# A change to a kernel

A Trainium2 kernel in raw Bass. Each change is traced through the code before it is run; then its result is given, and at the end why.

## The inputs

From the reference program:

~~~python
kernel_name = 'mk_conv_seq_d1_conv_nhwc512_ba675f'
_drawn_inputs = setup_inputs
def setup_inputs(seed: int = 0):
    np.random.seed(seed)
    _w = jnp.asarray
    def _rec_inputs():
        import jax
        import jax.numpy as jnp
        _gk = jax.random.key(seed)
        x = 7.22e-05 + 1 * jax.random.normal(jax.random.fold_in(_gk, 1), (16, 32, 32, 512), jnp.float32)
        return x
    x = _rec_inputs()
    def _L0_conv_setup():
        import jax, jax.numpy as jnp
        import numpy as np
        GROUPS = 32
        EPS = 1e-05
        HEAD_DIM = 64
        def group_norm(x, gamma, beta):
            B, L, C = x.shape
            g = x.reshape(B, L, GROUPS, C // GROUPS)
            mean = g.mean(axis=(1, 3), keepdims=True)
            var = g.var(axis=(1, 3), keepdims=True)
            g = (g - mean) * jax.lax.rsqrt(var + EPS)
            return g.reshape(B, L, C) * gamma + beta
        key = jax.random.key(seed)
        ks = jax.random.split(key, 4)
        B, H, W, C = (16, 32, 32, 512)
        x = jax.random.normal(ks[0], (B, H, W, C), dtype=jnp.float32)
        timesteps = jax.random.randint(ks[1], (B,), 0, 1000)
        gamma = jnp.ones((C,), jnp.float32)
        beta = jnp.zeros((C,), jnp.float32)
        w_qkv = jax.random.normal(ks[2], (C, 3 * C), dtype=jnp.float32) * (1.0 / np.sqrt(C))
        b_qkv = jnp.zeros((3 * C,), jnp.float32)
        w_out = jax.random.normal(ks[3], (C, C), dtype=jnp.float32) * (1.0 / np.sqrt(C))
        b_out = jnp.zeros((C,), jnp.float32)
        return {'x': x, 'timesteps': timesteps, 'gamma': gamma, 'beta': beta, 'w_qkv': w_qkv, 'b_qkv': b_qkv, 'w_out': w_out, 'b_out': b_out}
    _L0_conv_all = _L0_conv_setup()
    _L0_conv_in = {k: v for k, v in _L0_conv_all.items() if k in ('timesteps', 'gamma', 'beta', 'w_qkv', 'b_qkv', 'w_out', 'b_out', )}
    del _L0_conv_all
    return {
        "x": x,
        "L0_conv_timesteps": _L0_conv_in["timesteps"],
        "L0_conv_gamma": _L0_conv_in["gamma"],
        "L0_conv_beta": _L0_conv_in["beta"],
        "L0_conv_w_qkv": _L0_conv_in["w_qkv"],
        "L0_conv_b_qkv": _L0_conv_in["b_qkv"],
        "L0_conv_w_out": _L0_conv_in["w_out"],
        "L0_conv_b_out": _L0_conv_in["b_out"],
    }
def setup_inputs(seed=0):
    import zlib
    import numpy as np
    out = dict(_drawn_inputs(seed))
    spreads = {'L0_conv_gamma': (1.0, 0.2),
     'L0_conv_beta': (0.0, 0.1),
     'L0_conv_b_qkv': (0.0, 0.1),
     'L0_conv_b_out': (0.0, 0.1)}
    factors = {}
    for name, (base, spread) in spreads.items():
        noise = np.random.default_rng([zlib.crc32(name.encode()), seed]).standard_normal(out[name].shape)
        drawn = base * np.exp(spread * noise) if base else spread * noise
        out[name] = jnp.asarray(drawn.astype(out[name].dtype))
    for name, factor in factors.items():
        out[name] = (out[name] * factor).astype(out[name].dtype)
    return out
~~~

## The kernel

This version passes the check below. Parts that the changes do not touch are left out, as marked.

~~~python
from contextlib import ExitStack
import concourse.bass as bass
from concourse import mybir
F32 = mybir.dt.float32
F32R = mybir.dt.float32r
ALU = mybir.AluOpType
ACT = mybir.ActivationFunctionType
AX_X = mybir.AxisListType.X
P = 128
BATCH, HH, WW, C = 16, 32, 32, 512
L = HH * WW
D = 64
NH = C // D
NPAIR = NH // 2
CT = C // P
TT = L // P
HALF = 512
NHALF = L // HALF
GROUPS = 32
GC = C // GROUPS
EPS = 1e-5
SCALE = 1.0 / 8.0
STEPS = NH * TT
LAG = 2
NSLOT = 4
NRES = 4
QK_ORDER = [(1, 0), (1, 1), (0, 0), (0, 1)]
QK_ITEMS = len(QK_ORDER)
PV_COST, PART_COST = 0.9, 0.86
COST = {"x": 0.5, "group_mean": 0.1, "group_var": 0.1, "qk": 0.86, "v": 3.5, "max": 0.2, "max_row": 0.2,
        "denominator": 1.8, "reciprocal_row": 0.2, "out": 3.5}
READ = {"x": 0.8, "group_mean": 0.3, "group_var": 0.3, "qk": 3.5, "v": 1.5, "max": 0.8, "max_row": 0.4,
        "denominator": 0.4, "reciprocal_row": 0.4, "out": 0.8}
NO_BANK = ("qk_part", "statistics", "scale", "normalize")
def of_next(job):
    kind, n = job[0], job[1]
    return kind in ("qk", "qk_part") and (n == 0 or job[1:4] in EARLY) or kind in ("max", "max_row") and n < 2
EARLY = [(1, *QK_ORDER[0])]
def whole_qk(job):
    return [("qk_part", *job, ct) for ct in range(CT - 1)] + [("qk", *job)]
def schedule(prepare_next):
    ahead = [[] for _ in range(STEPS + 1)]
    behind = [[] for _ in range(STEPS + 1)]
    def project(jobs, start):
        for i, job in enumerate(jobs):
            entries = whole_qk(job)
            behind[start + 2 * i] += entries[:2]
            behind[start + 2 * i + 1] += entries[2:]
    def maxima(h, steps):
        for qt, s in enumerate(steps):
            ahead[s].append(("max", h, qt, 0))
            behind[s].insert(0, ("max", h, qt, 1))
    def qk_jobs(pair):
        return [(pair, *item) for item in QK_ORDER]
    for pair in range(1, NPAIR):
        jobs = [job for job in qk_jobs(pair) if job not in EARLY]
        project(jobs, 0 if pair == 1 else 16 * pair - 18)
    if prepare_next:
        for tt in range(TT):
            behind[38 + tt].append(("x", tt))
        for i in range(CT):
            behind[38 + TT // 2 + i].append(("statistics", i, 0))
        for i in range(CT):
            behind[38 + TT + i // 2].append(("statistics", i, 1))
        behind[48].append(("group_mean",))
        behind[49].append(("group_var",))
        behind[50].append(("scale",))
        for i in range(CT):
            behind[50 + i // 2].append(("normalize", i))
        project(qk_jobs(0), 52)
        maxima(0, range(59, 64))
    for h in range(2, NH):
        at = 8 * (h - 1) - 2
        maxima(h, range(at, at + 8))
        behind[at + 8].append(("max_row", h))
    for h in range(NH - 1):
        behind[8 * h + 9].append(("denominator", h))
        behind[8 * h + 10].append(("reciprocal_row", h))
    tail = ahead[STEPS]
    if prepare_next:
        max0 = [("max", 0, qt, i) for qt in range(5, TT) for i in range(NHALF)]
        max1 = [("max", 1, qt, i) for qt in range(TT) for i in range(NHALF)]
        tail += [("v", 0), *max0[:2], ("v", 1), ("denominator", NH - 1), *max0[2:4], ("v", 2)]
        tail += [("reciprocal_row", NH - 1), *max0[4:], *whole_qk(EARLY[0]), ("max_row", 0)]
        for tt in range(TT):
            tail += [("out", tt), *max1[2 * tt:2 * tt + 2]]
        tail += [("v", 3), ("max_row", 1)] + [("v", tt) for tt in range(4, TT)]
    else:
        tail += [("denominator", NH - 1), ("reciprocal_row", NH - 1)] + [("out", tt) for tt in range(TT)]
    return ahead, behind
def first_schedule():
    jobs = [("x", tt) for tt in range(TT)] + [("statistics", ct, i) for i in range(NHALF) for ct in range(CT)]
    jobs += [("group_mean",), ("group_var",), ("scale",)] + [("normalize", ct) for ct in range(CT)]
    for item in QK_ORDER:
        jobs += whole_qk((0, *item))
    jobs += [("max", 0, qt, half) for qt in range(TT) for half in range(NHALF)] + [("max_row", 0)]
    for job in EARLY:
        jobs += whole_qk(job)
    jobs += [("max", 1, qt, half) for qt in range(TT) for half in range(NHALF)] + [("max_row", 1)]
    return [jobs + [("v", tt) for tt in range(TT)]], [[]]
class Jobs:
    def __init__(self, schedule):
        self.ahead, self.behind = schedule
        self.bank, self.no, self.total = {}, {}, [0, 0]
        now, free, held = 0.0, [0.0, 0.0], None
        for a, b in zip(self.ahead, self.behind):
            now += PV_COST
            for n, job in enumerate(a + b):
                if n == len(a):
                    now += PV_COST
                part = job[0] == "qk_part"
                whole = ("qk", *job[1:4]) if part else job
                if job[0] in NO_BANK and not part:
                    continue
                if whole not in self.bank:
                    bank = 0 if free[0] <= free[1] else 1
                    if held is not None:
                        bank = 1 - held
                    self.bank[whole], self.no[whole] = bank, self.total[bank]
                    self.total[bank] += 1
                bank = self.bank[whole]
                now = max(now, free[bank]) + (PART_COST if part else COST[job[0]])
                if job[0] in ("qk", "qk_part"):
                    held = bank if part else None
                if not part:
                    free[bank] = now + READ[job[0]]
FIRST = Jobs(first_schedule())
LOOP = Jobs(schedule(True))
LAST = Jobs(schedule(False))
class Body:
    def __init__(self, b, prepares, jobs, loops):
        self.b = b
        self.prepares = prepares
        self.jobs, self.loops = jobs, loops
    def bank(self, job):
        return self.jobs.bank[("qk", *job[1:4]) if job[0] == "qk_part" else job]
    def before(self, bank):
        return 0 if self.loops is None else self.loops * LOOP.total[bank] + FIRST.total[bank]
    def free(self, job):
        return self.before(self.bank(job)) + self.jobs.no[job]
    def done(self, job):
        return self.before(self.bank(job)) + (self.jobs.no[job] + 1)
def build(nc, x, gamma, beta, w_qkv, b_qkv, w_out, b_out, out):
    x_flat = x.rearrange("b h w c -> (b h w c)")
    out_flat = out.rearrange("b h w c -> (b h w c)")
    with ExitStack() as ctx:
        def sb(name, shape, dt=F32):
            return ctx.enter_context(nc.sbuf_tensor(name, shape, dt))
        def ps(name, shape):
            return ctx.enter_context(nc.psum_tensor(name, shape, F32))
        def sem(name):
            return ctx.enter_context(nc.semaphore(name))
        wqkv = sb("wqkv", [P, CT, 3 * C])
        wout = sb("wout", [P, CT, C])
# ... lines 155 to 164 left out
        xn = sb("xn", [P, CT, L])
# ... lines 166 to 174 left out
        mul = sb("mul", [P, CT])
        off = sb("off", [P, CT])
# ... lines 177 to 192 left out
        o_cat = sb("o_cat", [P, NPAIR, L])
        recip_dram = nc.dram_tensor("recip_dram", [2, TT, P], F32, kind="Internal").ap()
        def res(tt):
            return prob[:, (tt % NRES) // 2, (tt % 2) * HALF:(tt % 2 + 1) * HALF]
        scores = ps("scores", [P, 2, L])
        pv = ps("pv", [P, L])
        spare = ps("spare", [P, 2, HALF])
# ... lines 200 to 202 left out
        s_x_load = [sem(f"s_x_load{i}") for i in range(2)]
        s_stat = sem("s_stat")
        s_rstd = sem("s_rstd")
        s_xn = sem("s_xn")
        s_filled = [sem(f"s_filled{i}") for i in range(2)]
        s_taken = [sem(f"s_taken{i}") for i in range(2)]
        s_qk_hi = sem("s_qk_hi")
# ... lines 210 to 225 left out
        s_o_norm = sem("s_o_norm")
# ... lines 227 to 229 left out
        NLOAD = 16 * (2 * CT + 2 + 2 * 2 + 2)
        NCONST = 4
        NSTAT = 7
        NSUM = TT - 1
        first = Body(None, 0, FIRST, None)
        last = Body(BATCH - 1, None, LAST, BATCH - 1)
        def looped(b):
            return Body(b, b + 1, LOOP, b)
        def half(i):
            return slice(i * HALF, (i + 1) * HALF)
        def tile(i):
            return slice(i * P, (i + 1) * P)
        def tokens(dram, start):
            return dram[bass.ds(start, P * C)].rearrange("(p c) -> p c", c=C)
        def image_of(body, job):
            return body.prepares if of_next(job) else body.b
        def last_of_banks(body, jobs):
            return [[job for job in jobs if body.bank(job) == i][-1] for i in range(2)
                    if any(body.bank(job) == i for job in jobs)]
        def qk_hi_value(body, job):
            _, pair, which, i = job
            return image_of(body, job) * (NPAIR * QK_ITEMS) + (QK_ITEMS * pair + QK_ORDER.index((which, i)) + 1)
        def divided_at(s):
            return s // TT - 2 if s % TT == 0 and s >= 2 * TT else None
# ... lines 254 to 256 left out
            def early(value):
                return value if isinstance(value, int) else sp.snap(value)
            def start_of(n, tt):
                return early(n * (L * C) + tt * P * C)
            def load_x(body, tt):
                n = body.prepares
                start = start_of(n, tt)
                if tt >= 2:
                    job = ("x", tt - 2)
                    sp.wait_ge(s_taken[body.bank(job)], body.done(job))
                elif body is not first:
                    sp.wait_ge(s_v_hi, n * TT)
                sp.dma_start(xt[:, tt % 2, :], tokens(x_flat, start)).then_inc(s_x_load[tt % 2], 16)
            def second_hi(body, job):
                _, pair, which, i = job
                slots = slice(2 * pair % NSLOT, 2 * pair % NSLOT + 2)
                sp.wait_ge(s_qk_hi, qk_hi_value(body, job))
                sp.dma_start((q_twin[D:P, slots, half(i)], k_aug[0:D, slots, half(i)])[which].bitcast(F32),
                             (q_twin, k_stack)[which][0:D, slots, half(i)].bitcast(F32)).then_inc(s_second_hi[(which, i) == QK_ORDER[-1]], 16)
            def shift_row(body, job):
                h = job[1]
                sp.wait_ge(s_taken[body.bank(job)], body.done(job))
                sp.dma_start(q_aug[D:D + 1, h % NSLOT, :].bitcast(F32).rearrange("a (t p) -> a t p", p=P),
                             neg_max[:, :].bitcast(F32)
                             ).then_inc(s_shift, 16)
            def recip_rows(body, job):
                h = job[1]
                rows = slice(D * (h % 2), D * (h % 2) + D)
                sp.wait_ge(s_taken[body.bank(job)], body.done(job))
                sp.dma_start(recip_dram[h % 2, :, :], recip_t[:, :]).then_inc(s_recip_row, 16)
                sp.wait_ge(s_recip_row, body.b * (16 * NH) + 16 * (h + 1))
                sp.dma_start(side[rows, :],
                             recip_dram[h % 2, :, :].rearrange("(a t) p -> a (t p)", a=1).broadcast_to([D, L])
                             ).then_inc(s_recip_all[h % 2], 16)
# ... lines 291 to 302 left out
            def store(body, job):
                tt = job[1]
                start = start_of(body.b, tt)
                sp.wait_ge(s_taken[body.bank(job)], body.done(job))
                sp.dma_start(tokens(out_flat, start), res(tt)).then_inc(s_store[tt % NRES], 16)
            def run(body):
                if body is not last:
                    load_x(body, 0)
                    load_x(body, 1)
                for s, (ahead, behind) in enumerate(zip(body.jobs.ahead, body.jobs.behind)):
                    if s == STEPS:
                        for tt in range(NRES):
                            load_res(body, tt)
                    for job in ahead + behind:
                        if job[0] == "x" and job[1] + 2 < TT:
                            load_x(body, job[1] + 2)
                        if job[0] == "qk":
                            second_hi(body, job)
                        if job[0] == "max_row":
                            shift_row(body, job)
                        if job[0] == "reciprocal_row":
                            recip_rows(body, job)
                        if job[0] == "out":
                            store(body, job)
                            if job[1] + NRES < TT:
                                load_res(body, job[1] + NRES)
# ... lines 329 to 346 left out
                sp.wait_ge(s_store[i], BATCH * 32)
        @block.tensor
        def _(pe):
            def project(job, bank, ct):
                pair, which, i = job[1:4]
                return pe.matmul(bank, wqkv[:, ct, which * C + pair * P:which * C + (pair + 1) * P],
                                 xn[:, ct, half(i)], start=(ct == 0), stop=(ct == CT - 1), skip_group_check=True)
            def do(body, job):
                kind = job[0]
                if kind in NO_BANK and kind != "qk_part":
                    return
                if kind == "qk_part":
                    whole = ("qk", *job[1:4])
                    bank = spare[:, body.bank(whole), :]
                    if job[4] == 0:
                        if not (body is first and body.jobs.no[whole] == 0):
                            pe.wait_ge(s_taken[body.bank(whole)], body.free(whole))
                        if job[1] == 0:
                            pe.wait_ge(s_xn, body.prepares * CT + CT)
                    project(whole, bank, job[4])
                    return
                if kind == "qk":
                    project(job, spare[:, body.bank(job), :], CT - 1).then_inc(s_filled[body.bank(job)], 1)
                    return
                bank = spare[:, body.bank(job), :]
                if not (body is first and body.jobs.no[job] == 0):
                    pe.wait_ge(s_taken[body.bank(job)], body.free(job))
                if kind == "x":
                    tt = job[1]
                    pe.wait_ge(s_x_load[tt % 2], body.prepares * (8 * TT) + 16 * (tt // 2 + 1))
                    for ct in range(CT):
                        mm = pe.transpose(bank[:, tile(ct)], xt[:, tt % 2, tile(ct)], ident[:, :])
                elif kind == "group_mean":
                    pe.wait_ge(s_stat, body.prepares * NSTAT + 2)
                    mm = pe.matmul(bank[:, 0:2 * CT], group[:, :], chan[:, :, :].rearrange("p t s -> p (t s)"),
                                   start=True, stop=True)
                elif kind == "group_var":
                    pe.wait_ge(s_stat, body.prepares * NSTAT + 4)
                    mm = pe.matmul(bank[:, 0:CT], group[:, :], dev2[:, :], start=True, stop=True)
                elif kind == "v":
                    for ct in range(CT):
                        mm = pe.matmul(bank, xn[:, ct, tile(job[1])], wqkv[:, ct, 2 * C:3 * C],
                                       start=(ct == 0), stop=(ct == CT - 1))
                elif kind == "max":
                    _, h, qt, i = job
                    if h % 2 == 0 and qt % (TT // 2) == 0 and i == 0:
# ... lines 393 to 396 left out
                        if other:
                            pe.wait_ge(s_taken[body.bank(other[-1])], body.done(other[-1]))
                        count = 16 if late else 16 * (QK_ITEMS - 1)
                        pe.wait_ge(s_second_hi[late], (image_of(body, job) * NPAIR + (h // 2 + 1)) * count)
# ... lines 401 to 412 left out
                elif kind == "reciprocal_row":
                    pe.wait_ge(s_o, body.b * NH + (job[1] + 1))
                    made = ("denominator", job[1])
                    if body.bank(made) != body.bank(job):
                        pe.wait_ge(s_taken[body.bank(made)], body.done(made))
                    mm = pe.transpose(bank[0:TT, 0:P], recip[:, :], ident[:, :])
                elif kind == "out":
                    if job[1] == 0:
                        pe.wait_ge(s_o_norm, body.b * NH + NH)
                    for ct in range(CT):
                        mm = pe.matmul(bank, o_cat[:, ct, tile(job[1])], wout[:, ct, :],
                                       start=(ct == 0), stop=(ct == CT - 1))
                mm.then_inc(s_filled[body.bank(job)], 1)
            def step_scores(b, s):
                h, kt = s // TT, s % TT
                slot = h % NSLOT
                if kt == 0:
                    pe.wait_ge(s_shift, b * (16 * NH) + 16 * (h + 1))
                if s >= 2:
                    pe.wait_ge(s_exp, b * STEPS + (s - 1))
                for i in range(NHALF):
                    pe.matmul(scores[:, s % 2, half(i)], k_stack[:, slot, tile(kt)], q_twin[:, slot, half(i)],
                              start=True, stop=False)
                for i in range(NHALF):
                    mm = pe.matmul(scores[:, s % 2, half(i)], k_aug[:, slot, tile(kt)], q_aug[:, slot, half(i)],
                                   start=False, stop=True)
                mm.then_inc(s_scores, 1)
            def step_pv(b, s):
                h, kt = s // TT, s % TT
                if kt == 0 and h > 0:
                    pe.wait_ge(s_o, b * NH + h)
                v = v_stack[:, kt, h // 2, 2 * (h % 2):2 * (h % 2) + 2, :].rearrange("p a d -> p (a d)")
                pe.wait_ge(s_hi, b * STEPS + (s + 1))
                for i in range(NHALF):
                    pe.matmul(pv[:, half(i)], v, prob_hi[:, s % 2, half(i)], start=(kt == 0), stop=False)
                pe.wait_ge(s_lo, b * STEPS + (s + 1))
                for i in range(NHALF):
                    mm = pe.matmul(pv[:, half(i)], v, prob_lo[:, s % 2, half(i)], start=False,
                                   stop=(kt == TT - 1))
                mm.then_inc(s_pv, 1)
            def run(body):
                for bank in range(2):
                    pe.wait_ge(s_taken[bank], body.before(bank))
                for s, (ahead, behind) in enumerate(zip(body.jobs.ahead, body.jobs.behind)):
                    if s < STEPS:
                        step_scores(body.b, s)
                    if s == STEPS:
                        pe.wait_ge(s_exp, body.b * STEPS + STEPS)
                    for n, job in enumerate(ahead):
                        if s == STEPS and n < LAG:
                            step_pv(body.b, s - LAG + n)
                        do(body, job)
                    if LAG <= s < STEPS:
                        step_pv(body.b, s - LAG)
                    for job in behind:
                        do(body, job)
# ... lines 469 to 471 left out
            for ct in range(CT):
                mm = pe.matmul(pv[:, half(0)], side[:, tile(ct)], wout[:, ct, :],
                               start=(ct == 0), stop=(ct == CT - 1))
            mm.then_inc(s_bias_ps, 1)
            for job in FIRST.ahead[0]:
                do(first, job)
# ... lines 478 to 481 left out
        def _(act):
            def do(body, job):
                kind = job[0]
                if kind in NO_BANK:
                    return
                bank = spare[:, body.bank(job), :]
                taken = s_taken[body.bank(job)]
                if kind in ("x", "qk", "v", "max_row", "reciprocal_row"):
                    act.wait_ge(s_filled[body.bank(job)], body.done(job))
                if kind == "x":
                    act.activation(xn[:, :, tile(job[1])], bank.rearrange("p (t c) -> p t c", t=CT), ACT.Copy
                                   ).then_inc(taken, 1)
                if kind == "qk":
                    _, pair, which, i = job
                    for e in range(2):
                        rows = slice(D * e, D * e + D)
                        hi = act.activation((q_twin, k_stack)[which][0:D, (2 * pair + e) % NSLOT, half(i)],
                                            bank[rows, :], ACT.Identity, bias=bqk[rows, which, pair:pair + 1])
                    hi.then_inc(s_qk_hi, 1)
                if kind == "v":
                    act.activation(v_stack[:, job[1], :, 0::3, :],
                                   bank.rearrange("p (a e d) -> p a e d", e=2, d=D), ACT.Copy).then_inc(s_v_hi, 1)
                if kind == "max_row":
                    h = job[1]
                    if not (body is first and h == 0):
                        act.wait_ge(s_shift, image_of(body, job) * (16 * NH) + 16 * h)
                    act.activation(neg_max[:, :], bank[0:TT, 0:P], ACT.Copy, scale=-1.0).then_inc(taken, 1)
                if kind == "reciprocal_row":
                    if job[1] > 0:
                        act.wait_ge(s_recip_row, body.b * (16 * NH) + 16 * job[1])
                    act.activation(recip_t[:, :], bank[0:TT, 0:P], ACT.Copy).then_inc(taken, 1)
            def step_exp(b, s):
                act.wait_ge(s_scores, b * STEPS + (s + 1))
                if s >= 2:
                    h, kt = (s - 2) // TT, (s - 2) % TT
                    act.wait_ge(s_lo, b * STEPS + (s - 1))
                    act.wait_ge(s_sum, b * (NH * NSUM) + NSUM * h + max(kt, 1))
                act.activation(prob[:, s % 2, :], scores[:, s % 2, :], ACT.Exp, scale=SCALE).then_inc(s_exp, 1)
            def step_hi(b, s):
                act.wait_ge(s_exp, b * STEPS + (s + 1))
                if s >= 2:
                    act.wait_ge(s_pv, b * STEPS + (s - 1))
                act.activation(prob_hi[:, s % 2, :], prob[:, s % 2, :], ACT.Copy).then_inc(s_hi, 1)
            def take_o_low(b, h):
                act.wait_ge(s_pv, b * STEPS + TT * (h + 1))
                if h >= 2:
                    act.wait_ge(s_o_norm, b * NH + (h - 1))
                to, frm = D * (h % 2), D * (1 - h % 2)
                act.activation(side[to:to + D, :], pv[frm:frm + D, :], ACT.Copy).then_inc(s_o_low, 1)
            def run(body):
                for s, (ahead, behind) in enumerate(zip(body.jobs.ahead, body.jobs.behind)):
                    if s < STEPS:
                        step_exp(body.b, s)
                        if s > TT and (s - LAG + 1) % TT == 0:
                            take_o_low(body.b, (s - LAG + 1) // TT - 1)
                        step_hi(body.b, s)
                    else:
                        take_o_low(body.b, NH - 1)
                    for job in ahead + behind:
                        do(body, job)
                if body is not last:
                    for i in range(NRES):
                        act.wait_ge(s_store[i], body.b * 32 + 32)
            act.wait_ge(s_load, NLOAD)
            for job in FIRST.ahead[0]:
                do(first, job)
# ... lines 548 to 551 left out
        def _(dve):
            def do(body, job):
                kind, n = job[0], body.prepares
                if kind not in NO_BANK:
                    bank = spare[:, body.bank(job), :]
                    taken = s_taken[body.bank(job)]
                if kind in ("group_mean", "group_var", "max", "denominator", "out"):
                    dve.wait_ge(s_filled[body.bank(job)], body.done(job))
                if kind == "statistics":
                    _, ct, i = job
# ... lines 562 to 579 left out
                if kind == "group_var":
                    dve.scalar_tensor_tensor(out=gvar[:, :], in0=bank[:, 0:CT], scalar=EPS, in1=grp[:, :, 1],
                                             op0=ALU.add, op1=ALU.add).then_inc(taken, 1)
                if kind == "scale":
                    dve.wait_ge(s_rstd, n + 1)
                    dve.tensor_tensor(mul[:, :], rstd[:, :], gamma_c[:, :], ALU.mult).then_inc(s_stat, 1)
                    dve.wait_ge(s_stat, n * NSTAT + 5)
                    dve.tensor_tensor(moff[:, :], grp[:, :, 0], mul[:, :], ALU.mult).then_inc(s_stat, 1)
                    dve.wait_ge(s_stat, n * NSTAT + 6)
                    dve.tensor_tensor(off[:, :], beta_c[:, :], moff[:, :], ALU.subtract).then_inc(s_stat, 1)
                if kind == "normalize":
                    ct = job[1]
                    if ct == 0:
                        dve.wait_ge(s_stat, n * NSTAT + 7)
                    dve.tensor_scalar(xn[:, ct, :], xn[:, ct, :], mul[:, ct:ct + 1], off[:, ct:ct + 1],
                                      ALU.mult, ALU.add).then_inc(s_xn, 1)
                if kind == "qk":
                    _, pair, which, i = job
                    dve.wait_ge(s_qk_hi, qk_hi_value(body, job))
# ... lines 599 to 627 left out
            def step_lo(b, s):
                dve.wait_ge(s_hi, b * STEPS + (s + 1))
                if s >= 2:
                    dve.wait_ge(s_pv, b * STEPS + (s - 1))
                dve.tensor_tensor(prob_lo[:, s % 2, :], prob[:, s % 2, :], prob_hi[:, s % 2, :], ALU.subtract
                                  ).then_inc(s_lo, 1)
            def add_o(b, h):
                rows = slice(D * (h % 2), D * (h % 2) + D)
                dve.wait_ge(s_o_low, b * NH + (h + 1))
                dve.tensor_tensor(o_cat[rows, h // 2, :], pv[rows, :], side[rows, :], ALU.add).then_inc(s_o, 1)
            def run(body):
                for s, (ahead, behind) in enumerate(zip(body.jobs.ahead, body.jobs.behind)):
                    if s == STEPS:
                        add_o(body.b, NH - 1)
                        for job in ahead:
                            do(body, job)
                        break
                    for job in ahead + behind:
                        if job[0] == "max":
                            do(body, job)
                    if s < STEPS:
                        if s > TT and (s - LAG + 1) % TT == 0:
                            add_o(body.b, (s - LAG + 1) // TT - 1)
                        step_lo(body.b, s)
                    for job in ahead + behind:
                        if job[0] != "max":
                            do(body, job)
            dve.memset(ones[:, :], 1.0).then_inc(s_const, 1)
            dve.memset(k_aug[D:D + 1, :, :].bitcast(F32), 1.0).then_inc(s_const, 1)
            dve.memset(side[:, half(1)], 1.0).then_inc(s_bias, 1)
            dve.wait_ge(s_load, NLOAD)
            dve.wait_ge(s_bias, 1)
# ... lines 660 to 670 left out
        def _(pool):
            def do(body, s, job):
                kind, b = job[0], body.b
                if kind == "group_var":
                    pool.wait_ge(s_taken[body.bank(job)], body.done(job))
                    pool.tensor_tensor(rstd[:, :], gvar[:, :], power[:, :], ALU.pow).then_inc(s_rstd, 1)
                if kind == "reciprocal_row" and job[1] == NH - 1:
                    divide(b, s, NH - 1)
                if kind == "out":
                    tt = job[1]
                    pool.wait_ge(s_res[tt % NRES], b * 32 + 16 * (tt // NRES + 1))
                    pool.tensor_tensor(res(tt), res(tt), bias_all[:, :], ALU.add).then_inc(s_res_bias, 1)
            def divide(b, s, h):
                rows = slice(D * (h % 2), D * (h % 2) + D)
                pool.wait_ge(s_sum, b * (NH * NSUM) + NSUM * (s // TT) + s % TT)
                pool.wait_ge(s_o, b * NH + (h + 1))
                pool.wait_ge(s_recip_all[h % 2], b * (8 * NH) + 16 * (h // 2 + 1))
                pool.tensor_tensor(o_cat[rows, h // 2, :], o_cat[rows, h // 2, :], side[rows, :], ALU.mult
                                   ).then_inc(s_o_norm, 1)
                pool.wait_ge(s_o_norm, b * NH + (h + 1))
            def step_sum(b, s):
                h, kt = s // TT, s % TT
                total = key_sum[:, h % 2, :]
                pool.wait_ge(s_exp, b * STEPS + (s + 1))
                if kt == 1:
                    if h >= 2:
                        pool.wait_ge(s_recip_row, b * (16 * NH) + 16 * (h - 1))
                    pool.tensor_tensor(total, prob[:, 0, :], prob[:, 1, :], ALU.add).then_inc(s_sum, 1)
                else:
                    pool.wait_ge(s_sum, b * (NH * NSUM) + NSUM * h + (kt - 1))
                    pool.tensor_tensor(total, total, prob[:, s % 2, :], ALU.add).then_inc(s_sum, 1)
            def run(body):
                for s, (ahead, behind) in enumerate(zip(body.jobs.ahead, body.jobs.behind)):
                    if s < STEPS and s % TT:
                        step_sum(body.b, s)
                    if divided_at(s) is not None:
                        divide(body.b, s, divided_at(s))
                    for job in ahead + behind:
                        do(body, s, job)
            pool.memset(ident[:, :], 0.0).then_inc(s_build, 1)
            pool.memset(group[:, :], 1.0 / GC).then_inc(s_build, 1)
            pool.memset(power[:, :], -0.5).then_inc(s_build, 1)
            pool.wait_ge(s_build, 3)
            pool.affine_select(out=ident[:, :], in_=ident[:, :], compare_op=ALU.not_equal, fill=1.0, base=0,
                               pattern=[[-1, P]], channel_multiplier=1).then_inc(s_const, 1)
            blocks = group[:, :].rearrange("p (g c) -> p g c", c=GC)
            pool.affine_select(out=blocks, in_=blocks, compare_op=ALU.is_ge, fill=0.0, base=0,
                               pattern=[[-GC, P // GC], [0, GC]], channel_multiplier=1).then_inc(s_build, 1)
            pool.wait_ge(s_build, 4)
            pool.affine_select(out=blocks, in_=blocks, compare_op=ALU.is_ge, fill=0.0, base=GC - 1,
                               pattern=[[GC, P // GC], [0, GC]], channel_multiplier=-1).then_inc(s_const, 1)
            pool.wait_ge(s_bias, 6)
            for job in FIRST.ahead[0]:
                do(first, 0, job)
            with pool.Fori(0, BATCH - 1) as b:
                run(looped(b))
            run(last)
_INS = {"x": "x", "L0_conv_gamma": "gamma", "L0_conv_beta": "beta", "L0_conv_w_qkv": "w_qkv",
        "L0_conv_b_qkv": "b_qkv", "L0_conv_w_out": "w_out", "L0_conv_b_out": "b_out"}
def kernel(**inputs):
# ... lines 731 to 735 left out
    for name, arg in _INS.items():
        a = np.ascontiguousarray(inputs[name])
        arrays[f"in_{arg}"] = a
        args[arg] = nc.dram_tensor(f"in_{arg}", a.shape, mybir.dt.from_np(a.dtype), kind="ExternalInput").ap()
    out = nc.dram_tensor("out_0", (BATCH, HH, WW, C), F32, kind="ExternalOutput").ap()
# ... lines 741 to 744 left out
~~~

## The check

Each version is built for the chip and then run in the instruction-level simulator with its race detector on. The run must end, and the outputs must be finite and agree with the reference within bounds. A version can fail by a data race, a semaphore race, a deadlock, NaN or inf, wrong values, a read of memory that it has not written, or a refusal by the build. The simulator fills memory that was never written with NaN and refuses most reads of bytes that still belong to an earlier tile.

## Change 1, to the kernel above

~~~diff
--- before.py
+++ after.py
@@ -26,101 +26,114 @@
 NRES = 4
 QK_ORDER = [(1, 0), (1, 1), (0, 0), (0, 1)]
 QK_ITEMS = len(QK_ORDER)
-PV_COST, PART_COST = 0.9, 0.86
-COST = {"x": 0.5, "group_mean": 0.1, "group_var": 0.1, "qk": 0.86, "v": 3.5, "max": 0.2, "max_row": 0.2,
-        "denominator": 1.8, "reciprocal_row": 0.2, "out": 3.5}
-READ = {"x": 0.8, "group_mean": 0.3, "group_var": 0.3, "qk": 3.5, "v": 1.5, "max": 0.8, "max_row": 0.4,
+EARLY = [(1, *QK_ORDER[0])]
+BIG = ("qk", "v", "out")
+NO_BANK = ("statistics", "scale", "normalize")
+STEP_COST, PART_COST = 0.9, 0.9
+COST = {"x": 0.5, "group_mean": 0.1, "group_var": 0.1, "max": 0.2, "max_row": 0.2, "denominator": 1.8,
+        "reciprocal_row": 0.2, "qk": PART_COST, "v": PART_COST, "out": PART_COST}
+READ = {"x": 0.8, "group_mean": 0.3, "group_var": 0.3, "qk": 3.3, "v": 1.5, "max": 0.8, "max_row": 0.4,
         "denominator": 0.4, "reciprocal_row": 0.4, "out": 0.8}
-NO_BANK = ("qk_part", "statistics", "scale", "normalize")
 def of_next(job):
     kind, n = job[0], job[1]
-    return kind in ("qk", "qk_part") and (n == 0 or job[1:4] in EARLY) or kind in ("max", "max_row") and n < 2
-EARLY = [(1, *QK_ORDER[0])]
-def whole_qk(job):
-    return [("qk_part", *job, ct) for ct in range(CT - 1)] + [("qk", *job)]
+    return kind == "qk" and (n == 0 or job[1:4] in EARLY) or kind in ("max", "max_row") and n < 2
+def whole(job, inside=()):
+    parts = [("part", job, ct) for ct in range(CT - 1)]
+    return [parts[0], *inside[:1], parts[1], parts[2], *inside[1:], job]
 def schedule(prepare_next):
     ahead = [[] for _ in range(STEPS + 1)]
     behind = [[] for _ in range(STEPS + 1)]
+    second = set()
     def project(jobs, start):
         for i, job in enumerate(jobs):
-            entries = whole_qk(job)
+            entries = whole(job)
             behind[start + 2 * i] += entries[:2]
             behind[start + 2 * i + 1] += entries[2:]
+            second.add(start + 2 * i + 1)
     def maxima(h, steps):
         for qt, s in enumerate(steps):
-            ahead[s].append(("max", h, qt, 0))
-            behind[s].insert(0, ("max", h, qt, 1))
+            job0, job1 = ("max", h, qt, 0), ("max", h, qt, 1)
+            if s in second:
+                behind[s] = [job0, *behind[s], job1]
+            else:
+                ahead[s].append(job0)
+                behind[s].append(job1)
     def qk_jobs(pair):
-        return [(pair, *item) for item in QK_ORDER]
+        return [("qk", pair, *item) for item in QK_ORDER]
     for pair in range(1, NPAIR):
-        jobs = [job for job in qk_jobs(pair) if job not in EARLY]
-        project(jobs, 0 if pair == 1 else 16 * pair - 18)
+        project([job for job in qk_jobs(pair) if job[1:] not in EARLY], 0 if pair == 1 else 16 * pair - 18)
     if prepare_next:
-        for tt in range(TT):
-            behind[38 + tt].append(("x", tt))
-        for i in range(CT):
-            behind[38 + TT // 2 + i].append(("statistics", i, 0))
-        for i in range(CT):
-            behind[38 + TT + i // 2].append(("statistics", i, 1))
-        behind[48].append(("group_mean",))
-        behind[49].append(("group_var",))
-        behind[50].append(("scale",))
-        for i in range(CT):
-            behind[50 + i // 2].append(("normalize", i))
         project(qk_jobs(0), 52)
         maxima(0, range(59, 64))
     for h in range(2, NH):
         at = 8 * (h - 1) - 2
         maxima(h, range(at, at + 8))
         behind[at + 8].append(("max_row", h))
+    if prepare_next:
+        for tt in range(TT):
+            behind[37 + tt].append(("x", tt))
+        for i in range(CT):
+            behind[37 + TT // 2 + i].append(("statistics", i, 0))
+        for i in range(CT):
+            behind[37 + TT + i // 2].append(("statistics", i, 1))
+        behind[47].append(("group_mean",))
+        behind[48].append(("group_var",))
+        behind[49].append(("scale",))
+        for i in range(CT):
+            behind[50 + i // 2].append(("normalize", i))
     for h in range(NH - 1):
         behind[8 * h + 9].append(("denominator", h))
         behind[8 * h + 10].append(("reciprocal_row", h))
     tail = ahead[STEPS]
     if prepare_next:
-        max0 = [("max", 0, qt, i) for qt in range(5, TT) for i in range(NHALF)]
-        max1 = [("max", 1, qt, i) for qt in range(TT) for i in range(NHALF)]
-        tail += [("v", 0), *max0[:2], ("v", 1), ("denominator", NH - 1), *max0[2:4], ("v", 2)]
-        tail += [("reciprocal_row", NH - 1), *max0[4:], *whole_qk(EARLY[0]), ("max_row", 0)]
+        def pair_of_max(h, qt):
+            return [("max", h, qt, i) for i in range(NHALF)]
+        tail += whole(("v", 0)) + whole(("v", 1), pair_of_max(0, 5)) + [("denominator", NH - 1)]
+        tail += whole(("v", 2), pair_of_max(0, 6)) + [("reciprocal_row", NH - 1)]
+        tail += whole(("v", 3), pair_of_max(0, 7)) + whole(("qk", *EARLY[0])) + [("max_row", 0)]
+        tail += whole(("v", 4))
         for tt in range(TT):
-            tail += [("out", tt), *max1[2 * tt:2 * tt + 2]]
-        tail += [("v", 3), ("max_row", 1)] + [("v", tt) for tt in range(4, TT)]
+            tail += whole(("out", tt), pair_of_max(1, tt))
+        tail += [("max_row", 1)]
+        for tt in range(5, TT):
+            tail += whole(("v", tt))
     else:
-        tail += [("denominator", NH - 1), ("reciprocal_row", NH - 1)] + [("out", tt) for tt in range(TT)]
+        tail += [("denominator", NH - 1), ("reciprocal_row", NH - 1)]
+        for tt in range(TT):
+            tail += whole(("out", tt))
     return ahead, behind
 def first_schedule():
     jobs = [("x", tt) for tt in range(TT)] + [("statistics", ct, i) for i in range(NHALF) for ct in range(CT)]
     jobs += [("group_mean",), ("group_var",), ("scale",)] + [("normalize", ct) for ct in range(CT)]
-    for item in QK_ORDER:
-        jobs += whole_qk((0, *item))
-    jobs += [("max", 0, qt, half) for qt in range(TT) for half in range(NHALF)] + [("max_row", 0)]
-    for job in EARLY:
-        jobs += whole_qk(job)
-    jobs += [("max", 1, qt, half) for qt in range(TT) for half in range(NHALF)] + [("max_row", 1)]
-    return [jobs + [("v", tt) for tt in range(TT)]], [[]]
+    for item in [(0, *item) for item in QK_ORDER] + EARLY:
+        jobs += whole(("qk", *item))
+    for h in range(2):
+        for tt in range(TT):
+            inside = [("max", h, tt, i) for i in range(NHALF)]
+            jobs += whole(("v", tt), inside) if h == 0 else inside
+        jobs += [("max_row", h)]
+    return [jobs], [[]]
 class Jobs:
     def __init__(self, schedule):
         self.ahead, self.behind = schedule
         self.bank, self.no, self.total = {}, {}, [0, 0]
         now, free, held = 0.0, [0.0, 0.0], None
         for a, b in zip(self.ahead, self.behind):
-            now += PV_COST
-            for n, job in enumerate(a + b):
+            now += STEP_COST
+            for n, entry in enumerate(a + b):
                 if n == len(a):
-                    now += PV_COST
-                part = job[0] == "qk_part"
-                whole = ("qk", *job[1:4]) if part else job
-                if job[0] in NO_BANK and not part:
+                    now += STEP_COST
+                if entry[0] in NO_BANK:
                     continue
-                if whole not in self.bank:
-                    bank = 0 if free[0] <= free[1] else 1
-                    if held is not None:
-                        bank = 1 - held
-                    self.bank[whole], self.no[whole] = bank, self.total[bank]
+                part = entry[0] == "part"
+                job = entry[1] if part else entry
+                if job not in self.bank:
+                    bank = 1 - held if held is not None else 0 if free[0] <= free[1] else 1
+                    self.bank[job], self.no[job] = bank, self.total[bank]
                     self.total[bank] += 1
-                bank = self.bank[whole]
+                bank = self.bank[job]
                 now = max(now, free[bank]) + (PART_COST if part else COST[job[0]])
-                if job[0] in ("qk", "qk_part"):
+                if job[0] in BIG:
                     held = bank if part else None
                 if not part:
                     free[bank] = now + READ[job[0]]
@@ -133,7 +146,7 @@
         self.prepares = prepares
         self.jobs, self.loops = jobs, loops
     def bank(self, job):
-        return self.jobs.bank[("qk", *job[1:4]) if job[0] == "qk_part" else job]
+        return self.jobs.bank[job[1] if job[0] == "part" else job]
     def before(self, bank):
         return 0 if self.loops is None else self.loops * LOOP.total[bank] + FIRST.total[bank]
     def free(self, job):
@@ -203,7 +216,7 @@
         s_x_load = [sem(f"s_x_load{i}") for i in range(2)]
         s_stat = sem("s_stat")
         s_rstd = sem("s_rstd")
-        s_xn = sem("s_xn")
+        s_xn = [sem(f"s_xn{i}") for i in range(2)]
         s_filled = [sem(f"s_filled{i}") for i in range(2)]
         s_taken = [sem(f"s_taken{i}") for i in range(2)]
         s_qk_hi = sem("s_qk_hi")
@@ -347,30 +360,43 @@
                 sp.wait_ge(s_store[i], BATCH * 32)
         @block.tensor
         def _(pe):
-            def project(job, bank, ct):
-                pair, which, i = job[1:4]
-                return pe.matmul(bank, wqkv[:, ct, which * C + pair * P:which * C + (pair + 1) * P],
-                                 xn[:, ct, half(i)], start=(ct == 0), stop=(ct == CT - 1), skip_group_check=True)
+            def big(body, job, ct):
+                kind, n = job[0], job[1]
+                bank = spare[:, body.bank(job), :]
+                if kind == "qk":
+                    _, pair, which, i = job
+                    stationary = wqkv[:, ct, which * C + pair * P:which * C + (pair + 1) * P]
+                    moving = xn[:, ct, half(i)]
+                elif kind == "v":
+                    stationary, moving = xn[:, ct, tile(n)], wqkv[:, ct, 2 * C:3 * C]
+                else:
+                    stationary, moving = o_cat[:, ct, tile(n)], wout[:, ct, :]
+                mm = pe.matmul(bank, stationary, moving, start=(ct == 0), stop=(ct == CT - 1), skip_group_check=True)
+                if ct == CT - 1:
+                    mm.then_inc(s_filled[body.bank(job)], 1)
+            def wait_free(body, job):
+                if not (body is first and body.jobs.no[job] == 0):
+                    pe.wait_ge(s_taken[body.bank(job)], body.free(job))
             def do(body, job):
                 kind = job[0]
-                if kind in NO_BANK and kind != "qk_part":
+                if kind in NO_BANK:
                     return
-                if kind == "qk_part":
-                    whole = ("qk", *job[1:4])
-                    bank = spare[:, body.bank(whole), :]
-                    if job[4] == 0:
-                        if not (body is first and body.jobs.no[whole] == 0):
-                            pe.wait_ge(s_taken[body.bank(whole)], body.free(whole))
-                        if job[1] == 0:
-                            pe.wait_ge(s_xn, body.prepares * CT + CT)
-                    project(whole, bank, job[4])
+                if kind in BIG:
+                    big(body, job, CT - 1)
                     return
-                if kind == "qk":
-                    project(job, spare[:, body.bank(job), :], CT - 1).then_inc(s_filled[body.bank(job)], 1)
+                if kind == "part":
+                    _, job, ct = job
+                    if ct == 0:
+                        wait_free(body, job)
+                        if job[:2] == ("qk", 0):
+                            for i in range(2):
+                                pe.wait_ge(s_xn[i], body.prepares * (CT // 2) + CT // 2)
+                        if job == ("out", 0):
+                            pe.wait_ge(s_o_norm, body.b * NH + NH)
+                    big(body, job, ct)
                     return
                 bank = spare[:, body.bank(job), :]
-                if not (body is first and body.jobs.no[job] == 0):
-                    pe.wait_ge(s_taken[body.bank(job)], body.free(job))
+                wait_free(body, job)
                 if kind == "x":
                     tt = job[1]
                     pe.wait_ge(s_x_load[tt % 2], body.prepares * (8 * TT) + 16 * (tt // 2 + 1))
@@ -383,10 +409,6 @@
                 elif kind == "group_var":
                     pe.wait_ge(s_stat, body.prepares * NSTAT + 4)
                     mm = pe.matmul(bank[:, 0:CT], group[:, :], dev2[:, :], start=True, stop=True)
-                elif kind == "v":
-                    for ct in range(CT):
-                        mm = pe.matmul(bank, xn[:, ct, tile(job[1])], wqkv[:, ct, 2 * C:3 * C],
-                                       start=(ct == 0), stop=(ct == CT - 1))
                 elif kind == "max":
                     _, h, qt, i = job
                     if h % 2 == 0 and qt % (TT // 2) == 0 and i == 0:
@@ -416,12 +438,6 @@
                     if body.bank(made) != body.bank(job):
                         pe.wait_ge(s_taken[body.bank(made)], body.done(made))
                     mm = pe.transpose(bank[0:TT, 0:P], recip[:, :], ident[:, :])
-                elif kind == "out":
-                    if job[1] == 0:
-                        pe.wait_ge(s_o_norm, body.b * NH + NH)
-                    for ct in range(CT):
-                        mm = pe.matmul(bank, o_cat[:, ct, tile(job[1])], wout[:, ct, :],
-                                       start=(ct == 0), stop=(ct == CT - 1))
                 mm.then_inc(s_filled[body.bank(job)], 1)
             def step_scores(b, s):
                 h, kt = s // TT, s % TT
@@ -451,6 +467,7 @@
                                    stop=(kt == TT - 1))
                 mm.then_inc(s_pv, 1)
             def run(body):
+                last_pv = (0, 1) if body is last else (0, CT)
                 for bank in range(2):
                     pe.wait_ge(s_taken[bank], body.before(bank))
                 for s, (ahead, behind) in enumerate(zip(body.jobs.ahead, body.jobs.behind)):
@@ -459,8 +476,8 @@
                     if s == STEPS:
                         pe.wait_ge(s_exp, body.b * STEPS + STEPS)
                     for n, job in enumerate(ahead):
-                        if s == STEPS and n < LAG:
-                            step_pv(body.b, s - LAG + n)
+                        if s == STEPS and n in last_pv:
+                            step_pv(body.b, s - LAG + last_pv.index(n))
                         do(body, job)
                     if LAG <= s < STEPS:
                         step_pv(body.b, s - LAG)
@@ -482,7 +499,13 @@
         def _(act):
             def do(body, job):
                 kind = job[0]
-                if kind in NO_BANK:
+                if kind == "normalize" and job[1] % 2 == 1:
+                    ct = job[1]
+                    if ct == 1:
+                        act.wait_ge(s_stat, body.prepares * NSTAT + 7)
+                    act.activation(xn[:, ct, :], xn[:, ct, :], ACT.Identity, bias=off[:, ct:ct + 1],
+                                   scale=mul[:, ct:ct + 1]).then_inc(s_xn[1], 1)
+                if kind in NO_BANK or kind == "part":
                     return
                 bank = spare[:, body.bank(job), :]
                 taken = s_taken[body.bank(job)]
@@ -552,6 +575,8 @@
         def _(dve):
             def do(body, job):
                 kind, n = job[0], body.prepares
+                if kind == "part":
+                    return
                 if kind not in NO_BANK:
                     bank = spare[:, body.bank(job), :]
                     taken = s_taken[body.bank(job)]
@@ -587,12 +612,12 @@
                     dve.tensor_tensor(moff[:, :], grp[:, :, 0], mul[:, :], ALU.mult).then_inc(s_stat, 1)
                     dve.wait_ge(s_stat, n * NSTAT + 6)
                     dve.tensor_tensor(off[:, :], beta_c[:, :], moff[:, :], ALU.subtract).then_inc(s_stat, 1)
-                if kind == "normalize":
+                if kind == "normalize" and job[1] % 2 == 0:
                     ct = job[1]
                     if ct == 0:
                         dve.wait_ge(s_stat, n * NSTAT + 7)
                     dve.tensor_scalar(xn[:, ct, :], xn[:, ct, :], mul[:, ct:ct + 1], off[:, ct:ct + 1],
-                                      ALU.mult, ALU.add).then_inc(s_xn, 1)
+                                      ALU.mult, ALU.add).then_inc(s_xn[0], 1)
                 if kind == "qk":
                     _, pair, which, i = job
                     dve.wait_ge(s_qk_hi, qk_hi_value(body, job))
@@ -636,21 +661,25 @@
                 dve.wait_ge(s_o_low, b * NH + (h + 1))
                 dve.tensor_tensor(o_cat[rows, h // 2, :], pv[rows, :], side[rows, :], ALU.add).then_inc(s_o, 1)
             def run(body):
+                late = []
                 for s, (ahead, behind) in enumerate(zip(body.jobs.ahead, body.jobs.behind)):
                     if s == STEPS:
+                        for job in late:
+                            do(body, job)
                         add_o(body.b, NH - 1)
                         for job in ahead:
                             do(body, job)
                         break
+                    early = ahead + behind[:[job[0] for job in behind + [("part",)]].index("part")]
+                    early = [job for job in early if job[0] == "max"]
+                    for job in early + late:
+                        do(body, job)
+                    if s > TT and (s - LAG + 1) % TT == 0:
+                        add_o(body.b, (s - LAG + 1) // TT - 1)
+                    step_lo(body.b, s)
+                    late = [job for job in behind if job[0] == "qk"]
                     for job in ahead + behind:
-                        if job[0] == "max":
-                            do(body, job)
-                    if s < STEPS:
-                        if s > TT and (s - LAG + 1) % TT == 0:
-                            add_o(body.b, (s - LAG + 1) // TT - 1)
-                        step_lo(body.b, s)
-                    for job in ahead + behind:
-                        if job[0] != "max":
+                        if job not in early + late:
                             do(body, job)
             dve.memset(ones[:, :], 1.0).then_inc(s_const, 1)
             dve.memset(k_aug[D:D + 1, :, :].bitcast(F32), 1.0).then_inc(s_const, 1)
~~~

### Trace

**1. Hunks, in order.**
- Tables: `EARLY`, `BIG`, `NO_BANK` and the costs move. `COST["qk"]` is 0.9 and `READ["qk"]` is 3.3.
- `whole`: builds `("part", job, ct)` entries for qk, v and out, with maxima placed inside.
- `schedule`: adds the `second` set and new maxima places, moves x from step 38 to 37, and builds a new tail.
- `first_schedule`: v parts are interleaved with head 0 maxima.
- `Jobs`, `Body.bank`: assign `spare` banks with `held` for every big job.
- `s_xn`: becomes two semaphores.
- Tensor queue: `big`, `wait_free`, and `last_pv` placing PV steps 62 and 63.
- Scalar queue: normalizes odd `ct` in `xn`.
- Vector queue: normalizes even `ct`. `run` gets `early` and `late` lists.

**2. Split normalize.** The scalar op reads `xn`, `mul` and `off`, all written earlier, after waiting for `s_stat` at `n * NSTAT + 7`. Scale and bias are [P,1] operands in SBUF, legal for ACTIVATE. `s_xn[0]` counts ct 0 and 2, `s_xn[1]` counts ct 1 and 3. The tensor queue waits for both at `prepares*2 + 2`. Each semaphore has one incrementing engine, so the counts hold.

**3. Accumulation groups.** Can maxima inside a v or out group clear its written bits? `bank = 1 - held` keeps them in the other 2 KiB bank while a group is open. The Trainium skill's PSUM page confines a first-matmul clear to the bank written. Closed.

**4. PV in the tail.** In the loop, `last_pv = (0, 4)` and indices 0..3 are v(0) whole, so PV 62 precedes v(0) and PV 63 precedes v(1). v(0) replaces `v_stack[:, 0]`, while PV 62 and 63 read kt 6 and 7. In the last body (0, 1) keeps one PV before each of the first two entries. The vector queue's `add_o` for head 7 needs PV 63, which sits behind no wait on `add_o`. Closed.

**5. New vector order.** A qk of step s is held in `late` and executed at step s+1 after `early`, through `for job in early + late`. `early` is every max in `ahead` plus every max in `behind` before the first part. The scalar qk only increments `s_qk_hi`, and the pool queue has no qk branch. In the printed lines the bank release for qk can therefore come only from the vector qk branch (partly left out). Question: can an early max of step s+1 depend, through tensor queue order, on release of the qk bank? That requires a bank count. Below, t is the model time when the qk ends on bank B, A is the other bank, and free[B] = t+3.3.

**6. Steps 17 and 18.** `second` holds 1, 3, 5, 15, 17, 19, 21, 31, 33, 35, 37, 53, 55, 57, 59. Step 17 behind is max, part, qk, max, denominator.
- The second max takes A: now t+0.2, free t+1.0.
- The denominator takes A: now t+2.8, free t+3.2.
- Step 18's ahead max at t+3.7 compares 3.2 with 3.3 and takes A.

The next part takes B in `behind`, where `late` can run, and the max after that part is not early. No cycle. Step 33 has the same form.

**7. Steps 21 and 22.** The max after qk leaves A free at t+1.0. Step 22 ahead: max on A, done 1.3, free 2.1. Behind at 2.2: `max_row(3)` compares 2.1 with 3.3 and takes A, free 2.8. Max i=1 takes A. B is not touched before `late`, so this passes.

**8. Step 57.** The denominator follows qk directly and A is long free, so it takes A. At step 58 the part takes A (2.2 against 3.3), and reciprocal_row goes to B after the part. `late` at 58 has no early max in front. This passes.

**9. Steps 37 and 38 of the looped body.** Pair 3 starts at 30, so its last qk `("qk",3,0,1)` ends at 37. Head 5 maxima run 30..37. The x jobs now start at 37, so behind[37] = [max(5,7,0), part, qk, max(5,7,1), x(0)].
- max(5,7,1): A, now t+0.2, free t+1.0.
- x(0): A (1.0 against 3.3), now t+1.5, free t+2.3.

Step 38, now t+2.4:
- ahead max(6,0,0): A (2.3 against 3.3), now 2.6, free 3.4.
- behind begins at 3.5. Its order is max_row(5) (appended in the head 5 pass), then max(6,0,1) (appended, as 38 is not in `second`), then x(1).
- `max_row(5)`: 3.4 against 3.3, so it takes **B**, now 3.7, free 4.1.
- max(6,0,1): 3.4 against 4.1, takes A.

**10. Following the queues at step 38.** The tensor queue emits max(6,0,0), PV 36, then max_row(5). Its `wait_free` asks `s_taken[B]` for `body.free`, a count including qk(3,0,1), the job just before it on B. That release is in the vector queue's `late`. behind[38] has no part, so the appended sentinel gives the index len(behind), and `early` = [max(6,0,0), max(6,0,1)]. The vector queue waits on `s_filled[A]` for max(6,0,1) before reaching `late`. Its fill is behind max_row(5) in the tensor queue.

Cycle: max_row(5) waits for the qk release, the qk waits behind max(6,0,1) on the vector queue, and max(6,0,1) waits behind max_row(5) on the tensor queue.

**11. Could anything break it?** The `s_taken[B]` wait is an exact running count over jobs on B, so no spare increment exists. Queues process their waits in program order, and the Trainium skill's PSUM page describes VectorE's queue as strict FIFO. The tensor engine's pull-ahead concerns only LDWEIGHTS and cannot move a later matmul across the blocked one. The 0.1 margin between 3.4 and 3.3 is far above floating-point rounding. Naming the banks 0 or 1 does not matter, as no tie arises. The first body runs its list in order, so it does not meet the cycle. The last body has no x, so its step 38 follows step 7's arithmetic. The first loop trip does contain it.

**12. Weighing.** No earlier race or wrong value was found. Other new parts (normalize split, held banks, `last_pv`) close. The cycle at step 38 of the first looped image does not depend on timing. The forecast is a deadlock: the tensor queue on `s_taken` for max_row(5), the vector queue on `s_filled` for max(6,0,1).

Verdict before the run: it deadlocks (chance of passing: 4 in 100).

### Result

The version failed with a semaphore race.

~~~text
SemaphoreRace: PE (I-646) waits for semaphore $114 s_second_hi0 >= 48, which can be met by SP (I-83) (incremented it to 16), SP (I-85) (incremented it to 32), SP (I-87) (incremented it to 48) and also by SP (I-85) (incremented it to 32), SP (I-87) (incremented it to 48), SP (I-91) (incremented it to 64): on hardware the wait may pass after either.
~~~

## Trying a fix

The tensor queue's wait at max(0,0,0) wants 48 on s_second_hi0: the first three pair 0 copies, I-83, I-85 and I-87. I-91 is the copy of EARLY's (1, 1, 0), also on s_second_hi0. The changed first_schedule appends EARLY directly after pair 0, so `second_hi` waits only for its s_qk_hi. Nothing puts I-91 after that PE wait, or after the earlier copies complete; 32, 48 and 64 may include it while I-83 is unfinished. EARLY must follow the first head 0 maximum; after max_row(0) restores the old order, and the loop already has it later. Separately, steps 9 to 11 hold: `early` reaches past max_row(5) at step 38. Ending it there lets `late` release the qk bank first.

~~~diff
--- before.py
+++ after.py
@@ -106,6 +106,6 @@
     jobs = [("x", tt) for tt in range(TT)] + [("statistics", ct, i) for i in range(NHALF) for ct in range(CT)]
     jobs += [("group_mean",), ("group_var",), ("scale",)] + [("normalize", ct) for ct in range(CT)]
-    for item in [(0, *item) for item in QK_ORDER] + EARLY:
-        jobs += whole(("qk", *item))
+    for item in QK_ORDER:
+        jobs += whole(("qk", 0, *item))
     for h in range(2):
         for tt in range(TT):
@@ -113,4 +113,7 @@
             jobs += whole(("v", tt), inside) if h == 0 else inside
         jobs += [("max_row", h)]
+        if h == 0:
+            for item in EARLY:
+                jobs += whole(("qk", *item))
     return [jobs], [[]]
 class Jobs:
@@ -671,5 +674,5 @@
                             do(body, job)
                         break
-                    early = ahead + behind[:[job[0] for job in behind + [("part",)]].index("part")]
+                    early = ahead + behind[:[job[0] in ("part", "max_row") for job in behind + [("part",)]].index(True)]
                     early = [job for job in early if job[0] == "max"]
                     for job in early + late:
~~~

I-91's copy now follows the PE wait through the EARLY matmuls, the scalar write and s_qk_hi, so it cannot stand in for I-83. Counts per bank are rebuilt from the list and stay exact. At step 38 only max(6,0,0), on the other bank, precedes `late`; max(6,0,1) follows step_lo. Steps 22 and 46 shift likewise without a new dependence. The left-out waits around `other` and the row maxima remain the main risk. Chance of passing: 77 in 100.

The patched version passed the check.

The run confirms that both semaphore race and predicted deadlock are absent; no run tested the `early` hunk alone, nor was the patched version run on a chip. "EARLY must follow the first head 0 maximum" is too strong: a wait in SP for the three copies would also order it. That `late` releases the bank rests on partly left-out lines. The cure gives up EARLY's earlier place, and the early second maxima at steps 22, 38 and 46.

## Why change 1 failed

An increment that a wait does not count is safe when it is ordered after the wait, or after the increments that the wait counts. The Trainium skill's DMA page gives the ground: two transfers in flight that share a semaphore can fill each other's counts. Before the change `first_schedule` kept `EARLY` behind head 0's `max_row`, so the copy could start only after PE's wait.

A chip could be harmed too: the maximum could read duplicated q rows not yet landed. Its matmuls are in left-out lines; that they read these rows is inferred from the wait in front of them.

The trace in hindsight. Step 1 described the `first_schedule` hunk only as interleaving v parts, and missed that `EARLY` moved ahead of head 0's maxima. No later step visited `s_second_hi`. Step 12's "No earlier race or wrong value was found" therefore rested on an untraced hunk. Step 11 cleared the first body of the cycle alone.

The needed arithmetic is printed in `count`, in the wait and in `.then_inc(s_second_hi[(which, i) == QK_ORDER[-1]], 16)`.

The cycle of steps 9 and 10 survives a recount, but the failing run did not show it, since the race was reported in the first body. In the patched version `early` stops at `max_row(5)`, so the held qk runs before `max(6,0,1)`. The error was one of coverage: the trace checked the prologue for the bank cycle only, so its verdict named a fault of the looped body, while the semaphore race in the prologue, which comes first, was never found.

To carry over. When a change moves work that issues a DMA to an earlier place, in a prologue or in a loop, list every DMA that increments a shared semaphore and check that those beyond a wait's count are ordered after that wait or after the increments it counts.
